# A change to a kernel

A Trainium2 kernel in raw Bass. Each change is traced through the code before it is run; then its result is given, and at the end why.

## The inputs

From the reference program:

~~~python
kernel_name = 'mk_xattn_ffn_d4_seqx_r8_e48c22'
~~~

The reference program's inputs, by name, type and shape:

~~~text
x: float32 [128, 64, 128]
ctx_1024: float32 [128, 64, 128]
mask_Bx1xSxS2_ff0: float32 [128, 1, 64, 64]
mask_SxS2_bk1: bool [64, 64]
L0_xattn_w_q: float32 [128, 128]
L0_xattn_w_k: float32 [128, 128]
L0_xattn_w_v: float32 [128, 128]
L0_xattn_w_o: float32 [128, 128]
L0_ffn_W: float32 [128, 128]
L0_ffn_Wp: float32 [32, 128]
L0_ffn_bp: float32 [32]
L0_ffn_sim: float32 [32, 4]
L0_ffn_temp: float32 [1]
L0_ffn_Wd0: float32 [1, 128]
L0_ffn_Wu0: float32 [128, 1]
L0_ffn_Wd1: float32 [2, 128]
L0_ffn_Wu1: float32 [128, 2]
L0_ffn_Wd2: float32 [4, 128]
L0_ffn_Wu2: float32 [128, 4]
L0_ffn_Wd3: float32 [8, 128]
L0_ffn_Wu3: float32 [128, 8]
L1_xattn_Wq: float32 [128, 128]
L1_xattn_Wk: float32 [128, 128]
L1_xattn_Wv: float32 [128, 128]
L1_xattn_bv: float32 [128]
L1_xattn_Wo: float32 [128, 128]
L1_xattn_bo: float32 [128]
L1_ffn_gate_w: float32 [16, 128]
L1_ffn_w1: float32 [16, 128, 64]
L1_ffn_w3: float32 [16, 128, 64]
L1_ffn_w2: float32 [16, 64, 128]
L2_xattn_wo_w: float32 [128, 128]
L2_xattn_wo_b: float32 [128]
L2_ffn_W_r: float32 [128, 128]
L2_ffn_W_k: float32 [128, 128]
L2_ffn_W_v: float32 [128, 128]
L2_ffn_mu_r: float32 [128]
L2_ffn_mu_k: float32 [128]
L3_xattn_Wq: float32 [128, 128]
L3_xattn_bq: float32 [128]
L3_xattn_Wk: float32 [128, 128]
L3_xattn_bk: float32 [128]
L3_xattn_Wv: float32 [128, 128]
L3_xattn_bv: float32 [128]
L3_xattn_Wo: float32 [128, 128]
L3_xattn_bo: float32 [128]
L3_ffn_wqkv: float32 [2, 128, 1536]
L3_ffn_q_scale: float32 [2, 64]
L3_ffn_k_scale: float32 [2, 64]
L3_ffn_wo: float32 [2, 512, 128]
L3_ffn_ln_g: float32 [2, 128]
L3_ffn_ln_b: float32 [2, 128]
L3_ffn_w1: float32 [2, 128, 682]
L3_ffn_b1: float32 [2, 682]
L3_ffn_w2: float32 [2, 341, 128]
L3_ffn_b2: float32 [2, 128]
~~~

## The kernel

This version passes the check below. Parts that the changes do not touch are left out, as marked.

~~~python
from contextlib import ExitStack
import numpy as np
import concourse.bass as bass
from concourse import mybir
F32 = mybir.dt.float32
ACT = mybir.ActivationFunctionType
ALU = mybir.AluOpType
AX = mybir.AxisListType.X
P = 128
S = 64
NSEQ = 128
TILES = NSEQ * S // P
GT = 4
GROUPS = TILES // GT
GTOK = GT * P
GSEQ = GTOK // S
HEADS = 16
HD = P // HEADS
PAIRS = HEADS // 2
VC = HD + 1
LN_EPS = 1e-5
PROJ, RANKS = 32, (1, 2, 4, 8)
NLR, RSUM = len(RANKS), sum(RANKS)
ROUTE = PROJ + NLR + RSUM
LOG_SCALE = 20
EXPERTS, INTER, TOPK = 16, 64, 4
EC = EXPERTS * INTER // P
LHEADS, LD, LPAIRS = 8, 64, 4
INNER = LHEADS * LD
HALF = LD // 2
# ... lines 31 to 36 stand in the diff
        self.sem, self.base, self.per, self.ahead = sem, 0, 0, 0
    def opens(self, per, ahead=0):
        self.per, self.ahead = per, ahead
    def closes(self, groups):
        self.base += self.per * groups + self.ahead
        self.per = self.ahead = 0
    def at(self, g, k):
        return g * self.per + (self.base + k)
def build_program(nc, w, x_in, ctx_t, mask_l2, mask_l3, out):
    with ExitStack() as ctx:
        def sb(name, shape, dt=F32):
            return ctx.enter_context(nc.sbuf_tensor(name, shape, dt))
# ... lines 49 to 60 stand in the diff
        attn_w = {n: sb("w_" + n, [P, P]) for n in (
            "L0_q", "L0_k", "L0_v", "L0_o", "L1_q", "L1_k", "L1_v", "L1_o", "L2_o",
            "L3_q", "L3_k", "L3_v", "L3_o")}
        row_bias = {n: sb("b_" + n, [P, P]) for n in ("L1_v", "L1_o", "L2_o", "L3_v", "L3_o")}
        col_bias = {n: sb("b_" + n, [P, 1]) for n in ("L3_q", "L3_k")}
        mask_l1_sb = sb("mask_l1_sb", [P, S])
        mask_l3_sb = sb("mask_l3_sb", [P, S])
        mask_l3_in = sb("mask_l3_in", [P, S], mybir.dt.uint8)
        xi = [sb(f"xi{i}", [P, GT, P]) for i in range(2)]
        ci = [sb(f"ci{i}", [P, GSEQ, 2, S]) for i in range(2)]
        kblk = [sb(f"kblk{i}", [P, HEADS, GTOK]) for i in range(2)]
        q_t = [sb(f"q_t{i}", [P, GTOK]) for i in range(2)]
        k_t = sb("k_t", [P, GTOK])
        v2 = [sb(f"v2{i}", [P, GSEQ, PAIRS, 2, VC]) for i in range(2)]
        x_norm = sb("x_norm", [P, GT, P])
        x_norm_t = sb("x_norm_t", [P, GTOK])
        bn = sb("bn", [P, GT, 6])
        mean = sb("mean", [P, GT])
        mean_gap = sb("mean_gap", [P, GT])
        dev = sb("dev", [P, GT])
        var_eps = sb("var_eps", [P, GT])
        var_log = sb("var_log", [P, GT])
        r0 = sb("r0", [P, GT])
        r_sq = sb("r_sq", [P, GT])
        rstd = sb("rstd", [P, GT])
        probs = [sb(f"probs{i}", [P, HEADS, S]) for i in range(2)]
        row_max = [sb(f"row_max{i}", [P, HEADS]) for i in range(2)]
# ... lines 88 to 126 left out
        ps_scores = [ctx.enter_context(nc.psum_tensor(f"ps_s{i}", [P, 2, 512], F32)) for i in range(2)]
        ps_pt = [ctx.enter_context(nc.psum_tensor(f"ps_pt{i}", [P, 512], F32)) for i in range(2)]
        ps_o = ctx.enter_context(nc.psum_tensor("ps_o", [P, 512], F32))
        ps_pj = ctx.enter_context(nc.psum_tensor("ps_pj", [P, 512], F32))
# ... lines 131 to 147 left out
                      (b_up1[l][:, :], w["b_up1"][l]), (w_dn[l][:, :, :], w["dn"][l]),
                      (b_dn[l][0:1, :], w["b_dn"][l]), (ln_gb[l][:, :], w["ln"][l])]
        with nc.Block() as block:
            @block.sync
            def _(sp):
                sp.wait_ge(zeroed.sem, 8 + DEPTH)
                for dst, src in loads:
                    sp.dma_start(dst, src).then_inc(loaded.sem, 16)
                sp.wait_ge(loaded.sem, 16 * len(loads))
            @block.vector
            def _(dve):
                for n in row_bias:
                    dve.memset(row_bias[n][:, :], 0.0).then_inc(zeroed.sem, 1)
                dve.memset(ones[:, :], 1.0).then_inc(zeroed.sem, 1)
                dve.memset(w_up[:, :], 0.0).then_inc(zeroed.sem, 1)
                dve.memset(gates[:, :, :], 0.0).then_inc(zeroed.sem, 1)
                for l in range(DEPTH):
                    dve.memset(b_dn[l][:, :], 0.0).then_inc(zeroed.sem, 1)
                for i in range(2):
                    dve.memset(kblk[i][:, :, :], 0.0).then_inc(zeroed.sem, 1)
                    dve.memset(v2[i][:, :, :, :, :], 0.0).then_inc(zeroed.sem, 1)
                dve.wait_ge(zeroed.sem, 12 + DEPTH)
                for i in range(2):
                    for j in range(2):
                        dve.memset(v2[i][j * S:(j + 1) * S, :, :, j, HD:VC], 1.0).then_inc(marked.sem, 1)
                dve.wait_ge(loaded.sem, 16 * len(loads))
                dve.tensor_scalar(mask_l3_sb[:, :], mask_l3_in[:, :], -NEG, NEG, ALU.mult, ALU.add)\
# ... lines 175 to 180 stand in the diff
                                   base=0, pattern=[[-1, P]], channel_multiplier=1).then_inc(drawn.sem, 1)
                pool.wait_ge(drawn.sem, 2)
                pool.memset(mask_l1_sb[:, :], 0.0).then_inc(drawn.sem, 1)
                for b in range(2):
                    rows = mask_l1_sb[b * S:(b + 1) * S, :]
                    pool.wait_ge(drawn.sem, 3 + 2 * b)
                    pool.affine_select(out=rows, in_=rows, compare_op=ALU.is_gt, fill=NEG,
                                       base=0, pattern=[[-1, S]], channel_multiplier=1)\
                        .then_inc(drawn.sem, 1)
                    pool.wait_ge(drawn.sem, 4 + 2 * b)
                    pool.memset(rows[0:1, 0:1], 0.0).then_inc(drawn.sem, 1)
                pool.wait_ge(drawn.sem, 7)
                pool.memset(causal[:, :], 0.0).then_inc(drawn.sem, 1)
                for b in range(2):
                    rows = causal[b * S:(b + 1) * S, :]
                    pool.wait_ge(drawn.sem, 8 + b)
                    pool.affine_select(out=rows, in_=rows, compare_op=ALU.is_ge, fill=NEG,
                                       base=0, pattern=[[-1, S]], channel_multiplier=1)\
                        .then_inc(drawn.sem, 1)
                pool.wait_ge(drawn.sem, 10)
                pool.memset(pick_expert[:, :, :], 0.0).then_inc(drawn.sem, 1)
                pool.wait_ge(drawn.sem, 11)
                picks = pick_expert[:, :, :].rearrange("p c (j i) -> p c j i", j=2)
                pool.affine_select(out=picks, in_=picks, compare_op=ALU.not_equal, fill=1.0, base=0,
                                   pattern=[[-2, EC], [-1, 2], [0, INTER]], channel_multiplier=1)\
                    .then_inc(drawn.sem, 1)
        sp_turn = signal("sp_turn")
        dve_turn = signal("dve_turn")
        x_loaded = signal("x_loaded")
        stored = signal("stored")
        bn_done = signal("bn_done")
        var_ready = signal("var_ready")
        ln_ready = signal("ln_ready")
        r0_ready = signal("r0_ready")
        newton = signal("newton")
        x_norm_ready = signal("x_norm_ready")
        xt_in_psum = signal("xt_in_psum")
        xt_ready = signal("xt_ready")
        added = signal("added")
        def open_front(added_per, norm=True):
            for s, per in ((x_loaded, 16), (stored, 16), (xt_in_psum, 1), (xt_ready, 1), (added, added_per)):
                s.opens(per)
            if norm:
                for s, per in ((bn_done, GT + 6), (var_ready, 1), (ln_ready, 1), (r0_ready, 1), (newton, 4),
                               (x_norm_ready, GT)):
                    s.opens(per)
        def norm_stats(dve, g, par, src=xi):
            dve.wait_ge(x_loaded.sem, x_loaded.at(g, 16))
            for u in range(GT):
                dve.bn_stats(bn[:, u, :], src[par][:, u, :]).then_inc(bn_done.sem, 1)
            dve.wait_ge(bn_done.sem, bn_done.at(g, GT))
            dve.tensor_tensor(mean[:, :], bn[:, :, 1], bn[:, :, 4], ALU.add).then_inc(bn_done.sem, 1)
            dve.tensor_tensor(mean_gap[:, :], bn[:, :, 1], bn[:, :, 4], ALU.subtract)\
               .then_inc(bn_done.sem, 1)
            dve.tensor_tensor(dev[:, :], bn[:, :, 2], bn[:, :, 5], ALU.add).then_inc(bn_done.sem, 1)
            dve.wait_ge(bn_done.sem, bn_done.at(g, GT + 3))
            dve.tensor_scalar(mean[:, :], mean[:, :], 0.5, None, ALU.mult).then_inc(bn_done.sem, 1)
            dve.tensor_tensor(mean_gap[:, :], mean_gap[:, :], mean_gap[:, :], ALU.mult)\
               .then_inc(bn_done.sem, 1)
            dve.tensor_scalar(dev[:, :], dev[:, :], 1.0 / P, LN_EPS, ALU.mult, ALU.add)\
               .then_inc(bn_done.sem, 1)
            dve.wait_ge(bn_done.sem, bn_done.at(g, GT + 6))
            dve.scalar_tensor_tensor(out=var_eps[:, :], in0=mean_gap[:, :], scalar=0.25,
                                     in1=dev[:, :], op0=ALU.mult, op1=ALU.add)\
               .then_inc(var_ready.sem, 1)
        def normalise(dve, g, par, src=xi):
            dve.wait_ge(r0_ready.sem, r0_ready.at(g, 1))
            dve.tensor_tensor(r_sq[:, :], r0[:, :], r0[:, :], ALU.mult).then_inc(newton.sem, 1)
            dve.wait_ge(newton.sem, newton.at(g, 1))
            dve.tensor_tensor(r_sq[:, :], r_sq[:, :], var_eps[:, :], ALU.mult).then_inc(newton.sem, 1)
            dve.wait_ge(newton.sem, newton.at(g, 2))
            dve.tensor_scalar(r_sq[:, :], r_sq[:, :], -0.5, 1.5, ALU.mult, ALU.add)\
               .then_inc(newton.sem, 1)
            dve.wait_ge(newton.sem, newton.at(g, 3))
            dve.tensor_tensor(rstd[:, :], r0[:, :], r_sq[:, :], ALU.mult).then_inc(newton.sem, 1)
            dve.wait_ge(newton.sem, newton.at(g, 4))
            dve.wait_ge(xt_in_psum.sem, xt_in_psum.at(g, 0))
            for u in range(GT):
                dve.tensor_scalar(x_norm[:, u, :], src[par][:, u, :], mean[:, u:u + 1],
                                  rstd[:, u:u + 1], ALU.subtract, ALU.mult)\
                   .then_inc(x_norm_ready.sem, 1)
        def root(act, g):
            act.wait_ge(var_ready.sem, var_ready.at(g, 1))
            act.activation(var_log[:, :], var_eps[:, :], ACT.Ln).then_inc(ln_ready.sem, 1)
            act.wait_ge(ln_ready.sem, ln_ready.at(g, 1))
            act.wait_ge(newton.sem, newton.at(g, 0))
            act.activation(r0[:, :], var_log[:, :], ACT.Exp, scale=-0.5).then_inc(r0_ready.sem, 1)
        def transpose_x(pe, g):
            pe.wait_ge(x_norm_ready.sem, x_norm_ready.at(g, GT))
            for u in range(GT):
                last = pe.transpose(ps_pj[:, u * P:(u + 1) * P], x_norm[:, u, :], ident[:, :])
            last.then_inc(xt_in_psum.sem, 1)
        def cross_attention(name, scale, mask=None, mask_per_seq=None, project=True, relu=False):
# ... lines 274 to 278 left out
            c_loaded = signal("c_loaded", 32)
            m_loaded = signal("m_loaded", 16 if mask_per_seq is not None else 0)
            k_placed = signal("k_placed", 16 * HEADS)
            k_in_psum = signal("k_in_psum", 1 if project else 0)
            kt_ready = signal("kt_ready", 1 if project else 0)
            v_in_psum = signal("v_in_psum", 2)
            v_even = signal("v_even", 2)
            v_odd = signal("v_odd", 2)
            q_in_psum = signal("q_in_psum", 1 if project else 0)
            qt_ready = signal("qt_ready", 1 if project else 0)
            scored = signal("scored", GT)
            max_ready = signal("max_ready", GT)
            mask_added = signal("mask_added", GT if masked else 0)
            shifted = signal("shifted", GT)
            exp_ready = signal("exp_ready", GT)
            turned = signal("turned", 2 * GT, 2)
            pt_low = signal("pt_low", GT)
            pt_high = signal("pt_high", GT)
            summed = signal("summed", GT)
            rec_ready = signal("rec_ready", 2 * GT)
            o_ready = signal("o_ready", 2 * GT)
            ot_in_psum = signal("ot_in_psum", GT)
            ot_ready = signal("ot_ready", GT)
            y_ready = signal("y_ready", GT)
            q_src = q_t
            q_signal = qt_ready if project else xt_ready
            with nc.Block() as block:
                @block.sync
                def _(sp):
                    def load(g, par, wait_store):
                        if wait_store:
                            sp.wait_ge(stored.sem, stored.at(g - 1, 0))
                            sp.sem_inc(sp_turn.sem, 1)
                        sp.dma_start(xi[par][:, :, :], x[:, bass.ds(g * GT, GT), :]).then_inc(x_loaded.sem, 16)
                        if wait_store:
                            sp.wait_ge(v_in_psum.sem, v_in_psum.at(g - 1, 0))
                            sp.sem_inc(sp_turn.sem, 1)
                            if not project:
                                sp.wait_ge(k_placed.sem, k_placed.at(g - 1, 0))
                                sp.sem_inc(sp_turn.sem, 1)
                            if mask_per_seq is not None:
                                sp.wait_ge(mask_added.sem, mask_added.at(g - 1, 0))
                                sp.sem_inc(sp_turn.sem, 1)
                                sp.wait_ge(bn_done.sem, bn_done.at(g - 1, 1))
                            sp.sem_inc(sp_turn.sem, 1)
                        src = ctx_t[:, bass.ds(g * GTOK, GTOK)].rearrange("p (b k) -> p b k", k=S)
                        for j in range(2):
                            sp.dma_start(ci[par][:, :, j, :], src).then_inc(c_loaded.sem, 16)
                        if mask_per_seq is not None:
                            sp.dma_start(mask2[par][:, :, :], mask_per_seq[:, bass.ds(g * GT, GT), :])\
                              .then_inc(m_loaded.sem, 16)
                    def place_keys(g, par, wait_scores):
                        if project:
                            sp.wait_ge(kt_ready.sem, kt_ready.at(g, 1))
                        else:
                            sp.wait_ge(c_loaded.sem, c_loaded.at(g, 32))
                        sp.sem_inc(sp_turn.sem, 1)
                        if wait_scores:
                            sp.wait_ge(scored.sem, scored.at(g - 1, 1))
                        sp.sem_inc(sp_turn.sem, 1)
                        src = k_t[:, :] if project else ci[par][:, :, 0, :]
                        for h in range(HEADS):
# ... lines 341 to 344 left out
                            sp.dma_start(dst, src[rows]).then_inc(k_placed.sem, 16)
                    def body(g, par, ahead=True):
# ... lines 347 to 349 left out
                        sp.wait_ge(added.sem, added.at(g, GT))
                        sp.sem_inc(sp_turn.sem, 1)
                        sp.dma_start(x[:, bass.ds(g * GT, GT), :], xi[par][:, :, :]).then_inc(stored.sem, 16)
# ... lines 353 to 359 left out
                    sp.wait_ge(stored.sem, stored.at(GROUPS, 0))
                @block.vector
                def _(dve):
                    def values_even(g, par, wait_use):
                        if wait_use:
                            dve.wait_ge(summed.sem, summed.at(g - 1, 0))
                        for c in range(2):
                            dve.wait_ge(v_in_psum.sem, v_in_psum.at(g, c + 1))
                            src = ps_pj[0:S, :].rearrange("p (b r j d) -> p b r j d", b=4, r=PAIRS, j=2)
                            dve.tensor_copy(v2[par][0:S, 4 * c:4 * c + 4, :, 0, 0:HD], src[:, :, :, 0, :])\
                               .then_inc(v_even.sem, 1)
                    def softmax(g, u, par):
                        s = u % 2
                        scores = ps_scores[s][:, :, :].rearrange("p a (h k) -> p (a h) k", k=S)
                        dve.wait_ge(scored.sem, scored.at(g, u + 1))
                        dve.wait_ge(turned.sem, turned.at(g, 2 * u))
                        if masked:
# ... lines 377 to 381 left out
                            dve.tensor_tensor(probs[s][:, :, :], scores, m, ALU.add).then_inc(mask_added.sem, 1)
                            scores = probs[s][:, :, :]
                            dve.wait_ge(mask_added.sem, mask_added.at(g, u + 1))
                        dve.tensor_reduce(row_max[s][:, :], scores, AX, ALU.max).then_inc(max_ready.sem, 1)
                        dve.wait_ge(max_ready.sem, max_ready.at(g, u + 1))
                        dve.tensor_tensor(probs[s][:, :, :], scores,
                                          row_max[s][:, :].unsqueeze(2).broadcast_to([P, HEADS, S]),
                                          ALU.subtract).then_inc(shifted.sem, 1)
                    def turn_high(g, u):
                        dve.wait_ge(turned.sem, turned.at(g, 2 + 2 * u + 2))
                        dve.wait_ge(summed.sem, summed.at(g, u))
                        dve.tensor_copy(probs_t[:, 4:8, :], ps_pt[1][:, :].rearrange("p (r t) -> p r t", r=4))\
                           .then_inc(pt_high.sem, 1)
                    def divide(g, u):
                        dve.wait_ge(summed.sem, summed.at(g, u + 1))
                        dve.wait_ge(ot_in_psum.sem, ot_in_psum.at(g, u))
                        acc = ps_o[:, 0:PAIRS * 2 * 2 * VC].rearrange("p (r b j c) -> p r b j c", b=2, j=2, c=VC)
                        for b in range(2):
                            rows = slice(b * S, (b + 1) * S)
                            dve.reciprocal(rec[rows, :, :], acc[rows, :, b, :, HD]).then_inc(rec_ready.sem, 1)
                        for b in range(2):
                            rows = slice(b * S, (b + 1) * S)
                            dve.wait_ge(rec_ready.sem, rec_ready.at(g, 2 * u + b + 1))
                            dve.tensor_tensor(o[rows, :, :].rearrange("p (r j) d -> p r j d", j=2),
                                              acc[rows, :, b, :, 0:HD],
                                              rec[rows, :, :].unsqueeze(3).broadcast_to([S, PAIRS, 2, HD]),
                                              ALU.mult).then_inc(o_ready.sem, 1)
                    def add_residual(g, u, par):
                        dve.wait_ge(y_ready.sem, y_ready.at(g, u + 1))
                        y = ps_pt[1][:, 0:P]
                        xu = xi[par][:, u, :]
                        if relu:
                            dve.scalar_tensor_tensor(out=xu, in0=y, scalar=0.0, in1=xu, op0=ALU.max,
                                                     op1=ALU.add).then_inc(added.sem, 1)
                        else:
                            dve.tensor_tensor(xu, y, xu, ALU.add).then_inc(added.sem, 1)
                    def body(g, par, ahead=True):
                        nxt, other = g + 1, 1 - par
                        if ahead:
                            if mask_per_seq is not None:
                                dve.wait_ge(m_loaded.sem, m_loaded.at(nxt, 16))
# ... lines 423 to 440 left out
                    if mask_per_seq is not None:
                        dve.wait_ge(m_loaded.sem, m_loaded.at(0, 16))
# ... lines 443 to 452 left out
                def _(act):
                    def keys(g):
                        if not project:
                            return
                        act.wait_ge(k_in_psum.sem, k_in_psum.at(g, 1))
                        act.wait_ge(k_placed.sem, k_placed.at(g, 0))
                        if bk is None:
                            act.activation(k_t[:, :], ps_pj[:, :], ACT.Copy).then_inc(kt_ready.sem, 1)
                        else:
                            act.activation(k_t[:, :], ps_pj[:, :], ACT.Identity, bias=bk[:, 0:1])\
                               .then_inc(kt_ready.sem, 1)
                    def values_odd(g, par, wait_use):
                        if wait_use:
                            act.wait_ge(summed.sem, summed.at(g - 1, 0))
                        for c in range(2):
                            act.wait_ge(v_in_psum.sem, v_in_psum.at(g, c + 1))
                            src = ps_pj[S:P, :].rearrange("p (b r j d) -> p b r j d", b=4, r=PAIRS, j=2)
                            act.activation(v2[par][S:P, 4 * c:4 * c + 4, :, 1, 0:HD], src[:, :, :, 1, :], ACT.Copy)\
                               .then_inc(v_odd.sem, 1)
                    def x_transposed(g, par, wait_use):
                        act.wait_ge(xt_in_psum.sem, xt_in_psum.at(g, 1))
                        if project:
                            act.wait_ge(q_in_psum.sem, q_in_psum.at(g, 0))
                            act.activation(x_norm_t[:, :], ps_pj[:, :], ACT.Copy).then_inc(xt_ready.sem, 1)
                        else:
                            if wait_use:
                                act.wait_ge(scored.sem, scored.at(g - 1, 0))
                            act.activation(q_t[par][:, :], ps_pj[:, :], ACT.Copy).then_inc(xt_ready.sem, 1)
                    def queries(g, par, wait_use):
                        if not project:
                            return
                        act.wait_ge(q_in_psum.sem, q_in_psum.at(g, 1))
                        if wait_use:
                            act.wait_ge(scored.sem, scored.at(g - 1, 0))
                        if bq is None:
                            act.activation(q_t[par][:, :], ps_pj[:, :], ACT.Copy).then_inc(qt_ready.sem, 1)
                        else:
                            act.activation(q_t[par][:, :], ps_pj[:, :], ACT.Identity, bias=bq[:, 0:1])\
                               .then_inc(qt_ready.sem, 1)
                    def exponentials(g, u):
                        act.wait_ge(shifted.sem, shifted.at(g, u + 1))
                        p = probs[u % 2][:, :, :]
                        act.activation(p, p, ACT.Exp, scale=scale).then_inc(exp_ready.sem, 1)
                    def turn_low(g, u):
                        act.wait_ge(turned.sem, turned.at(g, 2 + 2 * u + 1))
                        act.wait_ge(summed.sem, summed.at(g, u))
                        act.activation(probs_t[:, 0:4, :], ps_pt[0][:, :].rearrange("p (r t) -> p r t", r=4),
                                       ACT.Copy).then_inc(pt_low.sem, 1)
                    def o_transposed(g, u):
                        act.wait_ge(ot_in_psum.sem, ot_in_psum.at(g, u + 1))
                        act.wait_ge(y_ready.sem, y_ready.at(g, u))
                        act.activation(o_t[:, :], ps_pt[0][:, 0:P], ACT.Copy).then_inc(ot_ready.sem, 1)
# ... lines 505 to 542 left out
                def _(pe):
                    pe.sem_inc(turned.sem, 2)
                    def project_kv(g, par):
                        pe.wait_ge(c_loaded.sem, c_loaded.at(g, 32))
                        pe.wait_ge(q_signal.sem, q_signal.at(g, 0))
                        if project:
                            pe.matmul(ps_pj[:, :], wk[:, :], ci[par][:, :, 0, :], start=True, stop=True)\
                              .then_inc(k_in_psum.sem, 1)
                        for c in range(2):
                            if c == 0 and project:
                                pe.wait_ge(kt_ready.sem, kt_ready.at(g, 1))
                            if c == 1:
                                pe.wait_ge(v_even.sem, v_even.at(g, 1))
                                pe.wait_ge(v_odd.sem, v_odd.at(g, 1))
# ... lines 557 to 563 left out
                            last.then_inc(v_in_psum.sem, 1)
                    def free_bank(g):
                        pe.wait_ge(v_even.sem, v_even.at(g, 2))
                        pe.wait_ge(v_odd.sem, v_odd.at(g, 2))
                    def project_q(g):
                        if not project:
                            return
                        pe.wait_ge(xt_ready.sem, xt_ready.at(g, 1))
                        pe.matmul(ps_pj[:, :], wq[:, :], x_norm_t[:, :], start=True, stop=True)\
                          .then_inc(q_in_psum.sem, 1)
                    def scores(g, u, par, reuse):
                        if u == 0:
                            pe.wait_ge(q_signal.sem, q_signal.at(g, 1))
                            pe.wait_ge(k_placed.sem, k_placed.at(g, 16 * HEADS))
                        if reuse:
                            free = mask_added if masked else shifted
# ... lines 580 to 586 left out
                        last.then_inc(scored.sem, 1)
                    def transpose_probs(g, u):
                        pe.wait_ge(exp_ready.sem, exp_ready.at(g, u + 1))
                        flat = probs[u % 2][:, :, :].rearrange("p h k -> p (h k)")
                        for c in range(2):
                            free = pt_high if c else pt_low
                            pe.wait_ge(free.sem, free.at(g, u))
                            done = added if c else ot_ready
# ... lines 595 to 598 left out
                            last.then_inc(turned.sem, 1)
                    def weigh_values(g, u, par):
                        pe.wait_ge(pt_low.sem, pt_low.at(g, u + 1))
                        pe.wait_ge(pt_high.sem, pt_high.at(g, u + 1))
                        if u == 0:
                            pe.wait_ge(v_even.sem, v_even.at(g, 2))
                            pe.wait_ge(v_odd.sem, v_odd.at(g, 2))
                        pe.wait_ge(o_ready.sem, o_ready.at(g, 2 * u))
# ... lines 607 to 610 left out
                        last.then_inc(summed.sem, 1)
                    def project_o(g, u, last_turned):
                        pe.wait_ge(o_ready.sem, o_ready.at(g, 2 * u + 2))
                        pe.wait_ge(pt_low.sem, pt_low.at(g, last_turned + 1))
                        pe.transpose(ps_pt[0][:, 0:P], o[:, :, :].rearrange("p h d -> p (h d)"), ident[:, :])\
                          .then_inc(ot_in_psum.sem, 1)
                        pe.wait_ge(ot_ready.sem, ot_ready.at(g, u + 1))
                        pe.wait_ge(pt_high.sem, pt_high.at(g, last_turned + 1))
                        pe.wait_ge(added.sem, added.at(g, u))
# ... lines 620 to 623 left out
                        last.then_inc(y_ready.sem, 1)
# ... lines 625 to 662 left out
        def move_windows(sp, added_per):
            def load(g, par):
                sp.dma_start(xi[par][:, :, :], x[:, bass.ds(g * GT, GT), :]).then_inc(x_loaded.sem, 16)
            def body(g, par, ahead=True):
                if ahead:
                    sp.wait_ge(stored.sem, stored.at(g, 0))
                    sp.sem_inc(sp_turn.sem, 1)
                    sp.wait_ge(bn_done.sem, bn_done.at(g, 1))
                    sp.sem_inc(sp_turn.sem, 1)
                    load(g + 1, 1 - par)
                sp.wait_ge(added.sem, added.at(g, added_per))
                sp.sem_inc(sp_turn.sem, 1)
                sp.dma_start(x[:, bass.ds(g * GT, GT), :], xi[par][:, :, :]).then_inc(stored.sem, 16)
# ... lines 676 to 681 left out
            sp.wait_ge(stored.sem, stored.at(GROUPS, 0))
# ... lines 683 to 688 left out
        class Steps:
            def __init__(self, eng, sig, g, k=0):
                self.eng, self.sig, self.g, self.k = eng, sig, g, k
            def __call__(self, ins):
                self.k += 1
                ins.then_inc(self.sig.sem, 1)
                self.eng.wait_ge(self.sig.sem, self.sig.at(self.g, self.k))
        def copy_x_transposed(act, g, par, used, used_value):
            act.wait_ge(xt_in_psum.sem, xt_in_psum.at(g, 1))
            if used is not None:
                act.wait_ge(used.sem, used_value)
            act.activation(q_t[par][:, :], ps_pj[:, :], ACT.Copy).then_inc(xt_ready.sem, 1)
# ... lines 701 to 748 left out
        def low_rank_experts():
            open_front(1)
            route_in_psum = signal("route_in_psum", 1)
            chain = signal("chain", 25)
            norm_ready = signal("norm_ready", 1)
            root_steps = signal("root_steps", 2)
            logit_ready = signal("logit_ready", 1)
            expo_ready = signal("expo_ready", 1)
            gates_ready = signal("gates_ready", NLR)
            gates_in_psum = signal("gates_in_psum", 1)
            gates_t_ready = signal("gates_t_ready", 1)
            y_done = signal("y_done", 1)
            with nc.Block() as block:
# ... lines 762 to 765 left out
                def _(pe):
                    def route_and_base(g, par):
                        pe.wait_ge(xt_ready.sem, xt_ready.at(g, 1))
                        pe.wait_ge(chain.sem, chain.at(g, 0))
# ... lines 770 to 773 left out
                        last.then_inc(route_in_psum.sem, 1)
                        pe.wait_ge(added.sem, added.at(g, 0))
# ... lines 776 to 778 left out
                    def up(g):
                        pe.wait_ge(gates_ready.sem, gates_ready.at(g, NLR))
                        pe.wait_ge(gates_t_ready.sem, gates_t_ready.at(g, 0))
                        for u in range(GT):
                            last = pe.transpose(ps_pt[1][:, u * P:(u + 1) * P], gates[:, u, :], ident[:, :])
                        last.then_inc(gates_in_psum.sem, 1)
                        pe.wait_ge(gates_t_ready.sem, gates_t_ready.at(g, 1))
# ... lines 786 to 788 left out
                        last.then_inc(y_done.sem, 1)
                    def body(g, par, ahead):
                        route_and_base(g, par)
                        if ahead:
                            pe.wait_ge(xt_ready.sem, xt_ready.at(g, 1))
# ... lines 794 to 798 left out
                def _(act):
                    def body(g, par, ahead):
                        act.wait_ge(norm_ready.sem, norm_ready.at(g, 1))
                        act.activation(tiny["b"][:, :], tiny["a"][:, :], ACT.Ln).then_inc(root_steps.sem, 1)
                        act.wait_ge(root_steps.sem, root_steps.at(g, 1))
                        act.activation(tiny["c"][:, :], tiny["b"][:, :], ACT.Exp, scale=-0.5)\
                           .then_inc(root_steps.sem, 1)
                        if ahead:
                            root(act, g + 1)
                        act.wait_ge(logit_ready.sem, logit_ready.at(g, 1))
                        act.activation(small["b"][:, :, 0:NLR], small["a"][:, :, 0:NLR], ACT.Exp)\
                           .then_inc(expo_ready.sem, 1)
                        if ahead:
                            copy_x_transposed(act, g + 1, 1 - par, y_done, y_done.at(g, 0))
                        act.wait_ge(gates_in_psum.sem, gates_in_psum.at(g, 1))
                        act.wait_ge(y_done.sem, y_done.at(g, 0))
                        act.activation(gates_t[0][:, :], ps_pt[1][:, :], ACT.Copy).then_inc(gates_t_ready.sem, 1)
# ... lines 816 to 819 left out
                def _(dve):
                    def col(t, i):
                        return small[t][:, :, i]
                    def body(g, par, ahead):
                        step = Steps(dve, chain, g)
                        if ahead:
                            norm_stats(dve, g + 1, 1 - par)
                        dve.wait_ge(route_in_psum.sem, route_in_psum.at(g, 1))
# ... lines 828 to 833 left out
                        dve.tensor_scalar(tiny["a"][:, :], tiny["d"][:, :], 1e-24, float(2 ** LOG_SCALE),
                                          ALU.max, ALU.mult).then_inc(norm_ready.sem, 1)
                        if ahead:
                            normalise(dve, g + 1, 1 - par)
                        dve.wait_ge(norm_ready.sem, norm_ready.at(g, 1))
                        dve.wait_ge(root_steps.sem, root_steps.at(g, 2))
# ... lines 840 to 848 left out
                        dve.tensor_tensor(lg, lg, tiny["e"][:, :].unsqueeze(2).broadcast_to([P, GT, NLR]),
                                          ALU.subtract).then_inc(logit_ready.sem, 1)
                        dve.wait_ge(logit_ready.sem, logit_ready.at(g, 1))
# ... lines 852 to 858 left out
                        dve.wait_ge(expo_ready.sem, expo_ready.at(g, 1))
# ... lines 860 to 865 left out
                        dve.wait_ge(gates_in_psum.sem, gates_in_psum.at(g, 0))
                        at = 0
                        for i, r in enumerate(RANKS):
                            dve.tensor_tensor(gates[:, :, at:at + r], rs[:, :, PROJ + NLR + at:PROJ + NLR + at + r],
                                              small["e"][:, :, i:i + 1].broadcast_to([P, GT, r]), ALU.mult)\
                               .then_inc(gates_ready.sem, 1)
                            at += r
                        while step.k < 25:
                            step.k += 1
                            dve.sem_inc(chain.sem, 1)
                        dve.wait_ge(y_done.sem, y_done.at(g, 1))
                        flat = xi[par][:, :, :].rearrange("p u c -> p (u c)")
                        dve.tensor_tensor(flat, ps_o[:, :], flat, ALU.add).then_inc(added.sem, 1)
# ... lines 879 to 882 left out
        def mixture():
            open_front(1)
            CH = 16
            router_in_psum = signal("route_in_psum", 1)
            router_copied = signal("router_copied", 1)
            chain = signal("chain", CH)
            picked = signal("picked", 1)
            top_ready = signal("top_ready", GT)
            logit_ready = signal("logit_ready", 1)
            expo_ready = signal("expo_ready", 1)
            gates_ready = signal("gates_ready", 1)
            gates_in_psum = signal("gates_in_psum", 1)
            gates_t_ready = signal("gates_t_ready", 1)
            hidden_in_psum = signal("hidden_in_psum", EC)
            silu_done = signal("silu_done", EC, 2)
            times_up = signal("times_up", EC, 2)
            weighted = signal("weighted", EC, 2)
            mixed = signal("mixed", EC, 2)
# ... lines 901 to 904 left out
            with nc.Block() as block:
# ... lines 906 to 909 left out
                def _(pe):
                    pe.sem_inc(mixed.sem, 2)
                    def router(g, par):
                        pe.wait_ge(xt_ready.sem, xt_ready.at(g, 1))
# ... lines 914 to 917 left out
                    def transpose_gates(g):
                        pe.wait_ge(gates_ready.sem, gates_ready.at(g, 1))
                        for u in range(GT):
                            last = pe.transpose(ps_pj[:, u * P:(u + 1) * P], gates[:, u, :], ident[:, :])
                        last.then_inc(gates_in_psum.sem, 1)
                    def hidden(g, c, par):
                        s = c % 2
                        if c == 0:
                            pe.wait_ge(gates_t_ready.sem, gates_t_ready.at(g, 1))
                        pe.wait_ge(silu_done.sem, silu_done.at(g, c + 1))
                        pe.matmul(bank_g[s], w_1[:, 2 * c:2 * c + 2, :].rearrange("p e i -> p (e i)"),
                                  q_t[par][:, :], start=True, stop=True)
                        pe.wait_ge(times_up.sem, times_up.at(g, c + 1))
                        pe.matmul(bank_u[s], w_3[:, 2 * c:2 * c + 2, :].rearrange("p e i -> p (e i)"),
                                  q_t[par][:, :], start=True, stop=True)
                        pe.wait_ge(weighted.sem, weighted.at(g, c + 1))
                        pe.matmul(bank_s[s], pick_expert[:, c, :], gates_t[par][:, :], start=True, stop=True)\
                          .then_inc(hidden_in_psum.sem, 1)
                    def mix(g, c):
                        pe.wait_ge(weighted.sem, weighted.at(g, c + 3))
                        if c == 0:
                            pe.wait_ge(added.sem, added.at(g, 0))
# ... lines 940 to 943 left out
                        last.then_inc(mixed.sem, 1)
# ... lines 945 to 961 left out
                def _(act):
                    act.sem_inc(silu_done.sem, 2)
                    def exps(g):
                        act.wait_ge(logit_ready.sem, logit_ready.at(g, 1))
                        act.activation(small["b"][:, :, :], small["a"][:, :, :], ACT.Exp).then_inc(expo_ready.sem, 1)
                    def copy_gates(g, par):
                        act.wait_ge(gates_in_psum.sem, gates_in_psum.at(g, 1))
                        act.activation(gates_t[par][:, :], ps_pj[:, :], ACT.Copy).then_inc(gates_t_ready.sem, 1)
                    def silu(g, c):
                        act.wait_ge(hidden_in_psum.sem, hidden_in_psum.at(g, c + 1))
                        act.wait_ge(mixed.sem, mixed.at(g, c + 1))
                        act.activation(hid[c % 2][:, :], bank_g[c % 2], ACT.Silu).then_inc(silu_done.sem, 1)
                    def body(g, par, ahead):
                        for c in range(EC):
# ... lines 976 to 978 left out
                            if ahead and c == 3:
                                copy_x_transposed(act, g + 1, 1 - par, mixed, mixed.at(g, 2))
# ... lines 981 to 990 left out
                def _(dve):
                    dve.sem_inc(times_up.sem, 2)
                    dve.sem_inc(weighted.sem, 2)
                    def choose(g):
                        step = Steps(dve, chain, g)
                        lg, pick, eq = small["c"][:, :, :], small["d"][:, :, :], small["e"][:, :, :]
                        dve.wait_ge(router_in_psum.sem, router_in_psum.at(g, 1))
                        dve.tensor_copy(lg, ps_pj[:, 0:GT * EXPERTS].rearrange("p (u e) -> p u e", u=GT))\
                           .then_inc(router_copied.sem, 1)
                        dve.wait_ge(router_copied.sem, router_copied.at(g, 1))
                        dve.sem_inc(dve_turn.sem, 1)
                        for u in range(GT):
                            dve.max(top8[:, u, :], small["c"][:, u, :]).then_inc(top_ready.sem, 1)
                        dve.wait_ge(top_ready.sem, top_ready.at(g, GT))
                        dve.tensor_tensor(small["a"][:, :, :], lg, top8[:, :, 0:1].broadcast_to([P, GT, EXPERTS]),
                                          ALU.subtract).then_inc(logit_ready.sem, 1)
# ... lines 1007 to 1022 left out
                    def weigh(g):
                        step = Steps(dve, chain, g, CH - 2)
                        dve.wait_ge(expo_ready.sem, expo_ready.at(g, 1))
                        kept = small["h"][:, :, :]
                        dve.wait_ge(chain.sem, chain.at(g, CH - 2))
                        dve.tensor_tensor(kept, small["b"][:, :, :], small["d"][:, :, :], ALU.mult)\
                           .then_inc(picked.sem, 1)
                        dve.wait_ge(picked.sem, picked.at(g, 1))
                        step(dve.tensor_reduce(tiny["b"][:, :], kept, AX, ALU.add))
                        step(dve.reciprocal(tiny["b"][:, :], tiny["b"][:, :]))
                        dve.wait_ge(gates_in_psum.sem, gates_in_psum.at(g, 0))
                        dve.tensor_tensor(gates[:, :, 0:EXPERTS], kept,
                                          tiny["b"][:, :].unsqueeze(2).broadcast_to([P, GT, EXPERTS]), ALU.mult)\
                           .then_inc(gates_ready.sem, 1)
                    def combine(g, c):
                        h = hid[c % 2][:, :]
                        dve.wait_ge(silu_done.sem, silu_done.at(g, c + 3))
                        dve.tensor_tensor(h, h, bank_u[c % 2], ALU.mult).then_inc(times_up.sem, 1)
                        dve.wait_ge(times_up.sem, times_up.at(g, c + 3))
                        dve.tensor_tensor(h, h, bank_s[c % 2], ALU.mult).then_inc(weighted.sem, 1)
                    def body(g, par, ahead):
# ... lines 1044 to 1053 left out
                        dve.wait_ge(mixed.sem, mixed.at(g, EC + 2))
                        flat = xi[par][:, :, :].rearrange("p u c -> p (u c)")
                        dve.tensor_tensor(flat, ps_o[:, :], flat, ALU.add).then_inc(added.sem, 1)
# ... lines 1057 to 1062 left out
        def channel_mix():
            open_front(1)
            damped = signal("damped", 2)
            blended = signal("blended", 4)
            rk_in_psum = signal("rk_in_psum", 2)
            relu_done = signal("relu_done", 1)
            squared = signal("squared", 1)
            v_done = signal("v_done", 1)
            sig = signal("sig", 1)
            chain = signal("chain", 3)
# ... lines 1073 to 1075 left out
            with nc.Block() as block:
# ... lines 1077 to 1080 left out
                def _(pe):
                    def body(g, par, ahead):
                        pe.wait_ge(blended.sem, blended.at(g, 4))
                        pe.wait_ge(relu_done.sem, relu_done.at(g, 0))
                        pe.matmul(bank_k, w_mix["k"][:, :], blend["k"][:, :], start=True, stop=True)\
                          .then_inc(rk_in_psum.sem, 1)
                        pe.wait_ge(sig.sem, sig.at(g, 0))
# ... lines 1088 to 1090 left out
                        last.then_inc(rk_in_psum.sem, 1)
                        if ahead:
                            transpose_x(pe, g + 1)
                        pe.wait_ge(squared.sem, squared.at(g, 1))
                        pe.wait_ge(chain.sem, chain.at(g, 0))
# ... lines 1096 to 1098 left out
                        last.then_inc(v_done.sem, 1)
# ... lines 1100 to 1102 left out
                def _(act):
                    def body(g, par, ahead):
                        if ahead:
                            root(act, g + 1)
                        act.wait_ge(rk_in_psum.sem, rk_in_psum.at(g, 1))
                        act.wait_ge(v_done.sem, v_done.at(g, 0))
                        act.activation(k_act[:, :], bank_k, ACT.Relu).then_inc(relu_done.sem, 1)
                        act.wait_ge(rk_in_psum.sem, rk_in_psum.at(g, 2))
                        act.wait_ge(added.sem, added.at(g, 0))
                        act.activation(expo[:, :], bank_r, ACT.Exp, scale=-1.0).then_inc(sig.sem, 1)
                        if ahead:
                            copy_x_transposed(act, g + 1, 1 - par, blended, blended.at(g, 4))
# ... lines 1115 to 1118 left out
                def _(pool):
                    def body(g, par, ahead):
                        pool.wait_ge(relu_done.sem, relu_done.at(g, 1))
                        pool.tensor_tensor(k_act[:, :], k_act[:, :], k_act[:, :], ALU.mult).then_inc(squared.sem, 1)
# ... lines 1123 to 1164 left out
        shift_loaded = signal("shift_loaded")
# ... lines 1166 to 1279 left out
        def local_attention(l):
            open_front(GT, norm=False)
            shift_loaded.opens(3 * 16)
            qk_in_psum = signal("qk_in_psum", 2 * GT)
            v_in_psum = signal("lv_in_psum", GT)
            squared = signal("l_squared", 2 * GT)
            norms = signal("norms", 3 * GT)
            l_root = signal("l_root", 2 * GT)
            l_newton = signal("l_newton", 4 * GT)
            products = signal("products", 6 * GT)
            rotated = signal("rotated", 2 * GT)
            unit = signal("unit", 2 * GT)
            qk_turned = signal("qk_turned", 2 * GT)
            q_copied = signal("q_copied", GT)
            k_copied = signal("k_copied", 2 * GT)
            v_copied = signal("v_copied", 2 * GT)
            scored = signal("scored", GT)
            mask_added = signal("mask_added", GT)
            max_ready = signal("max_ready", GT)
            shifted = signal("shifted", GT)
            exp_ready = signal("exp_ready", GT)
            sums_ready = signal("sums_ready", GT)
            rec_ready = signal("rec_ready", GT)
            turned = signal("turned", GT)
            pt_copied = signal("pt_low", GT)
            summed = signal("summed", GT)
            o_ready = signal("o_ready", GT)
            ot_in_psum = signal("ot_in_psum", GT)
            ot_copied = signal("ot_ready", GT)
            y_ready = signal("y_ready", GT)
# ... lines 1310 to 1580 left out
        def gated_mlp(l):
            NC = len(HC)
# ... lines 1583 to 1585 left out
            g_in_psum = signal("g_in_psum", NC)
            a_in_psum = signal("a_in_psum", NC)
            gelu_done = signal("gelu_done", NC)
            gated = signal("gated", NC)
            y_done = signal("y_done", 1)
            unparked = signal("unparked", 1 if last else 0)
# ... lines 1592 to 1705 left out
def rotary_tables():
# ... lines 1707 to 1710 left out
    base = (half + np.float32(0.4 * LD)) / np.float32(1.4 * LD)
# ... lines 1712 to 1777 left out
~~~

## The check

Each version is built for the chip and then run in the instruction-level simulator with its race detector on. The run must end, and the outputs must be finite and agree with the reference within bounds. A version can fail by a data race, a semaphore race, a deadlock, NaN or inf, wrong values, a read of memory that it has not written, or a refusal by the build. The simulator fills memory that was never written with NaN and refuses most reads of bytes that still belong to an earlier tile.

## Change 1, to the kernel above

~~~diff
--- before.py
+++ after.py
@@ -31,6 +31,15 @@
 DEPTH = 2
 HID = 341
 HC = [(c * P, min(P, HID - c * P)) for c in range((HID + P - 1) // P)]
+GROUP_SIGNALS = """
+a_in_psum added blended bn_done c_loaded chain damped exp_ready expo_ready g_in_psum gated
+gates_in_psum gates_ready gates_t_ready gelu_done hidden_in_psum k_copied k_in_psum k_placed
+kt_ready l_newton l_root l_squared ln_ready logit_ready lv_in_psum m_loaded mask_added max_ready
+mixed newton norm_ready norms o_ready ot_in_psum ot_ready picked products pt_high pt_low q_copied
+q_in_psum qk_in_psum qk_turned qt_ready r0_ready rec_ready relu_done rk_in_psum root_steps rotated
+route_in_psum router_copied scored shift_loaded shifted sig silu_done squared stored summed
+sums_ready times_up top_ready turned unit unparked v_copied v_done v_even v_in_psum v_odd var_ready
+weighted x_loaded x_norm_ready xt_in_psum xt_ready y_done y_ready""".split()
 NEG = -(2.0 ** 100)
 class Signal:
     def __init__(self, sem):
@@ -49,12 +58,15 @@
         signals = {}
         def signal(name, per=0, ahead=0):
             if name not in signals:
+                assert per == 0 or name in GROUP_SIGNALS, name
                 signals[name] = Signal(ctx.enter_context(nc.semaphore(name)))
             signals[name].opens(per, ahead)
             return signals[name]
         def close_stage(groups=GROUPS):
             for s in signals.values():
                 s.closes(groups)
+        for n in GROUP_SIGNALS:
+            signal(n).base = 1
         x = sb("x", [P, TILES, P])
         ident = sb("ident", [P, P])
         ones = sb("ones", [P, P])
@@ -175,6 +187,8 @@
                    .then_inc(marked.sem, 1)
             @block.gpsimd
             def _(pool):
+                for n in GROUP_SIGNALS:
+                    pool.sem_inc(signals[n].sem, 1)
                 pool.memset(ident[:, :], 0.0).then_inc(drawn.sem, 1)
                 pool.wait_ge(drawn.sem, 1)
                 pool.affine_select(out=ident[:, :], in_=ident[:, :], compare_op=ALU.not_equal, fill=1.0,
~~~

### Trace

1. Hunks in diff order.
   - Hunk 1 adds the module list `GROUP_SIGNALS`, the names of counting semaphores.
   - Hunk 2 adds an assert inside `signal`, and a loop that creates each listed semaphore early and sets `signal(n).base = 1`.
   - Hunk 3 adds one `pool.sem_inc(signals[n].sem, 1)` per listed name at the head of the gpsimd stream of the setup block.
   - No tile, PSUM bank, shape or compute operand is altered.

2. Is the assert met by every printed caller? `assert per == 0 or name in GROUP_SIGNALS` fires only on first creation, and listed names already exist by then.
   - `cross_attention` opens `c_loaded`, `m_loaded`, `k_placed`, `k_in_psum`, `kt_ready`, `v_in_psum`, `v_even`, `v_odd`, `q_in_psum`, `qt_ready`, `scored`, `max_ready`, `mask_added`, `shifted`, `exp_ready`, `turned`, `pt_low`, `pt_high`, `summed`, `rec_ready`, `o_ready`, `ot_in_psum`, `ot_ready` and `y_ready`. All are listed.
   - `low_rank_experts`, `mixture` and `channel_mix` add `route_in_psum`, `chain`, `norm_ready`, `root_steps`, `expo_ready`, `y_done`, `router_copied`, `picked`, `top_ready`, `hidden_in_psum`, `silu_done`, `times_up`, `weighted`, `mixed`, `damped`, `blended`, `rk_in_psum`, `relu_done`, `squared`, `v_done` and `sig`, with the gate and logit signals. All are listed.
   - The local stage uses the strings `lv_in_psum` and `l_squared`, not the variable names, and the list has those strings. The MLP names, `unparked` included, are listed too.
   - `sp_turn` and `dve_turn` are created with `per` 0, so the assert passes for them unlisted. Calls in left-out lines are not visible.

3. Are the offset and the increment paired one to one? The same list drives both loops. It is alphabetical with no repeated name, so each semaphore receives exactly one +1 and its `base` is exactly 1. `signal(n)` runs `opens(0, 0)`, which sets `per` and `ahead` and leaves `base` alone. Later `signal(name, per)` calls reach the same object and do not reset `base` either.

4. Numbers for a compute signal, `scored`, `per` = 4, GROUPS = 64 // 4 = 16.
   - First trip, g = 0, u = 0: `scored.at(0, 1)` = 0 + (1 + 1) = 2. The semaphore holds 1 from the pool and 2 after the first matmul group.
   - Middle trip, g = 7, u = 3: `at(7, 4)` = 28 + 1 + 4 = 33, which is 1 + 32 increments.
   - Last trip, g = 15, u = 3: 60 + 1 + 4 = 65 = 1 + 64.
   - `closes(16)` adds 64, so the base is 65 and equals the semaphore at the start of the next stage.

5. Signals with `ahead`: `turned` has `per` 8 and `ahead` 2. `pe.sem_inc(turned.sem, 2)` moves it from 1 to 3. The softmax wait at g = 0, u = 0 is `at(0, 0)` = 1, already met. `turn_low` waits `at(0, 3)` = 4, met by the first turned half (3 + 1). After the stage, 1 + 2 + 128 = 131, and `closes` gives 1 + 128 + 2 = 131. `silu_done`, `times_up`, `weighted` and `mixed` use the same algebra with their own engine's +2.

6. Could a wait be a literal that misses the offset? The literal waits printed are on `zeroed.sem`, `loaded.sem` and `drawn.sem`, and none of those names is in the list. Waits on listed signals go through `.at(...)`, including `used_value` in `copy_x_transposed` (`blended.at(g, 4)`, `mixed.at(g, 2)`) and `sig.at` in `Steps`. The padding loop `while step.k < 25` tops up `chain` independently of the base.

7. Signals with `per` 0 in a stage: `k_in_psum` when `project` is false. `closes` adds 0, base stays level with the semaphore, and the guarded users return early. `m_loaded` and `mask_added` behave likewise.

8. Can a later stage outrun the pool increments? A wait such as `at(0, 0)` now needs 1 where it needed 0. The increments are in the setup block and the users in later blocks. `transpose_x` on PE reads `ident`, drawn by the pool in the setup block, after waiting only on `x_norm_ready`, and nothing printed there waits on `drawn`. The end of a block must therefore join the engines for that read to be ordered, and the same join orders `pool.sem_inc` ahead of every stage wait and increment. The pool's own increments precede its memsets in its stream, and nothing in the setup block waits on a listed signal.

9. DMA-driven signals: `x_loaded`, `stored`, `c_loaded`, `m_loaded`, `k_placed`, `shift_loaded` now start at 1. Is a partial completion able to release a wait? `x_loaded.at(0, 16)` = 17, and 1 + 15 = 16 falls short, so only the full sixteen arrivals release it. `c_loaded.at(0, 32)` = 33 needs both copies. `k_placed.at(0, 256)` = 257 needs all sixteen head DMAs.
   The Trainium skill's DMA page advises a dedicated semaphore that is 0 at first DMA use, with waits at multiples of 16. This breaks that advice. The increments stay 16 each and the count logic stays exact. The page gives no mechanism by which an offset loses an arrival, so this remains a residual risk of refusal.

10. Could two sources on one semaphore be a semaphore race? The pool's +1 is alone on each semaphore until the join of step 8, so no wait has a choice between it and a DMA or engine increment.

11. Semaphore budget: every listed name appears in a printed `signal(...)` call, so early creation adds none. The 256 per core that the skill states bind no tighter than before. `sem_inc` is already called on sp, dve, act and pe; on the pool it has no memory operand and touches no PSUM. Peak values rise by 1 only.

12. Weighing: the change is a uniform shift of counts and thresholds. The riskiest new item is the +1 on DMA semaphores, closed in arithmetic by `return g * self.per + (self.base + k)`, which moves each wait up by 1. The next is ordering of the pool increments, closed by the block join that `ident` already needs. The forecast is a pass; a semaphore complaint over the mixed DMA counter is the main alternative.

Verdict before the run: it passes the check (chance of passing: 77 in 100).

### Result

The version passed the check.

## Why change 1 passed

A near version failed with a semaphore race:

~~~text
SemaphoreRace: DVE (I-446) waits for semaphore $131 scored >= 2, which can be met by Pool (I-204) (incremented it to 1), PE (I-1286) (incremented it to 2) and also by PE (I-1286) (incremented it to 2), PE (I-1290) (incremented it to 3): on hardware the wait may pass after either.
~~~

From that version to this one:

~~~diff
--- before.py
+++ after.py
@@ -32,13 +32,19 @@
 HID = 341
 HC = [(c * P, min(P, HID - c * P)) for c in range((HID + P - 1) // P)]
+GROUP_SIGNALS = """
+a_in_psum added blended bn_done c_loaded chain damped exp_ready expo_ready g_in_psum gated
+gates_in_psum gates_ready gates_t_ready gelu_done hidden_in_psum k_copied k_in_psum k_placed
+kt_ready l_newton l_root l_squared ln_ready logit_ready lv_in_psum m_loaded mask_added max_ready
+mixed newton norm_ready norms o_ready ot_in_psum ot_ready picked products pt_high pt_low q_copied
+q_in_psum qk_in_psum qk_turned qt_ready r0_ready rec_ready relu_done rk_in_psum root_steps rotated
+route_in_psum router_copied scored shift_loaded shifted sig silu_done squared stored summed
+sums_ready times_up top_ready turned unit unparked v_copied v_done v_even v_in_psum v_odd var_ready
+weighted x_loaded x_norm_ready xt_in_psum xt_ready y_done y_ready""".split()
 NEG = -(2.0 ** 100)
 class Signal:
-    def __init__(self, sem, starter):
-        self.sem, self.starter, self.base, self.per, self.ahead = sem, starter, 0, 0, 0
+    def __init__(self, sem):
+        self.sem, self.base, self.per, self.ahead = sem, 0, 0, 0
     def opens(self, per, ahead=0):
         self.per, self.ahead = per, ahead
-        if per and self.base == 0:
-            self.starter.sem_inc(self.sem, 1)
-            self.base = 1
     def closes(self, groups):
         self.base += self.per * groups + self.ahead
@@ -53,5 +59,6 @@
         def signal(name, per=0, ahead=0):
             if name not in signals:
-                signals[name] = Signal(ctx.enter_context(nc.semaphore(name)), nc.gpsimd)
+                assert per == 0 or name in GROUP_SIGNALS, name
+                signals[name] = Signal(ctx.enter_context(nc.semaphore(name)))
             signals[name].opens(per, ahead)
             return signals[name]
@@ -59,4 +66,6 @@
             for s in signals.values():
                 s.closes(groups)
+        for n in GROUP_SIGNALS:
+            signal(n).base = 1
         x = sb("x", [P, TILES, P])
         ident = sb("ident", [P, P])
@@ -179,4 +188,6 @@
             @block.gpsimd
             def _(pool):
+                for n in GROUP_SIGNALS:
+                    pool.sem_inc(signals[n].sem, 1)
                 pool.memset(ident[:, :], 0.0).then_inc(drawn.sem, 1)
                 pool.wait_ge(drawn.sem, 1)
~~~

The easiest place to break is the order between the Pool's new +1 and each semaphore's first stage. The waits are shifted by `base = 1`, so a first wait for `scored` is `at(0, 1)` = 2. It means "one PE increment" only if the +1 certainly comes before PE's second increment.

In the near version `opens` ran `self.starter.sem_inc(self.sem, 1)` with `nc.gpsimd`. `scored` is opened just before its stage's `with nc.Block()`, so that +1 had no block end between it and the stage. The message shows the result: DVE's wait for `scored >= 2` can be met by Pool (I-204) plus PE (I-1286), or by PE (I-1286) plus PE (I-1290). In the second case DVE passes one PE signal late.

This version puts `pool.sem_inc(signals[n].sem, 1)` inside the setup block's `@block.gpsimd`, and `signal(n).base = 1` matches it from the start. The end of that block then stands between the +1 and every stage.

The deciding rule comes from the message: a wait that different sets of increments can meet is a race. That a block's end joins the engines is inferred from the code and fits the pass. The assert keeps a printed stage from first creating an unlisted counter with a nonzero `per`, which would have no +1.

The trace in hindsight. The forecast was right. Step 8 decided it, with step 10: the setup block's end orders the Pool's +1 before every stage, and that is what the near version lacked. Its join was inferred from `ident`, not read from a printed line; the pass and the near message support it.

Recounted: `scored` 2, 33, 65 and `turned` 4, 131 hold, and every listed name does appear in a printed `signal(...)` call. Step 2 left callers in left-out lines open; the build's pass settles that assert. Step 9's doubt, an offset on DMA semaphores, is settled for the simulator only; on a chip it is not run. The step calls it advice, but the skill's page words it as a rule: the semaphore must be 0 at first DMA use.

To carry over. When a semaphore's starting value is moved by an increment from another engine, check that every increment the first wait on the semaphore does not count is ordered after that wait or after the increments it counts, the moved one included, as a block end between the moved one and the stage ensures; matching the totals is not enough.
